# A change to a kernel

A Trainium2 kernel in raw Bass for eight cores. Each change is traced through the code before it is run; then its result is given, and at the end why.

## The inputs

The reference program's inputs, by name, type and shape, before any split over the cores:

~~~text
L0_attn_a_x: float32 [2, 2048, 256]
L0_attn_a_wq: float32 [256, 48]
L0_attn_a_wk: float32 [256, 48]
L0_attn_a_wv: float32 [256, 256]
L0_attn_a_wo: float32 [256, 256]
L0_attn_a_head_dirs: float32 [16, 3]
L0_attn_a_scale: float32 [1]
L0_attn_b_w_qkv: float32 [768, 256]
L0_attn_b_b_qkv: float32 [768]
L0_attn_b_w_out: float32 [256, 256]
L0_attn_b_b_out: float32 [256]
L0_ffn_router_w: float32 [256, 8]
L0_ffn_router_b: float32 [8]
L0_ffn_expert_w: float32 [8, 256, 256]
L0_ffn_expert_b: float32 [8, 256]
~~~

## The kernel

This version passes the check below. Parts that the changes do not touch are left out, as marked.

~~~python
from contextlib import ExitStack
import numpy as np
import concourse.bass as bass
from concourse import mybir
F32 = mybir.dt.float32
BF16 = mybir.dt.bfloat16
ALU = mybir.AluOpType
ACT = mybir.ActivationFunctionType
AX = mybir.AxisListType.X
ds = bass.ds
P = 128
N_CORES = 8
B, T, C, H = 2, 2048, 256, 16
HD = C // H
KC = C // P
NT = T // P
CH = 4
NCH = NT // CH
CW = CH * P
NE = 8
CORES_PER_BATCH = N_CORES // B
OWN = T // CORES_PER_BATCH
OWN_TILES = OWN // P
CHUNK_STEPS = 3
LN_EPS = 1e-5
MASKED = -1e30
BANK = 512
A_TERMS = [(0, 0), (0, 1), (0, 2), (1, 0), (1, 1), (2, 0)]
# ... lines 29 to 34 stand in the diff
NORMALISE_AT = 14
CLIP = 1.0 - 1e-7
POWER = -3.2
PAIRS = NT // 2
BY_PE = (5, 7, 9, 11, 13, 15)
RING = 5
ONE8, TWO8 = 0x38, 0x40
class Linked:
    def __init__(self, eng, sem, base=0):
        self.eng, self.sem, self.base, self.n = eng, sem, base, 0
    def __call__(self, ins):
        self.n += 1
        ins.then_inc(self.sem, 1)
        self.eng.wait_ge(self.sem, self.base + self.n)
def hybrid_kernel(nc, io):
    with ExitStack() as whole:
        def sb(name, shape, dt=F32, ctx=whole):
            return ctx.enter_context(nc.sbuf_tensor(name, shape, dt))
        def ps(name, shape, dt=F32, ctx=whole):
            return ctx.enter_context(nc.psum_tensor(name, shape, dt))
        VO = sb("VO", [P, H, NT, HD])
        STATS = sb("STATS", [P, 2, NT])
        MEAN, RS = STATS[:, 0, :], STATS[:, 1, :]
        identf = sb("identf", [P, P])
        X = sb("X", [P, NT, C])
        own_out = X[:, CH:CH + OWN_TILES, :]
        parts_a = {s: nc.dram_tensor(f"parts_a_{s}", [H, len(A_TERMS), A_D, T], BF16).ap() for s in "qk"}
        parts_b = {s: nc.dram_tensor(f"parts_b_{s}", [H, 3, HD, T], BF16).ap() for s in "qk"}
# ... lines 63 to 65 left out
        def chunk_stats(link, n, scratch):
# ... lines 67 to 76 left out
            link(nc.vector.tensor_scalar(RS[:, ds(n * CH, CH)], meanvar[:, :, 1], LN_EPS, None, ALU.add))
# ... lines 78 to 80 left out
        def rstd_stage(name):
            with ExitStack() as ctx:
                rooted = ctx.enter_context(nc.semaphore(name + "_rooted"))
                with nc.Block() as block:
                    @block.scalar
                    def _(act):
                        nc.scalar.activation(RS[:], RS[:], ACT.Sqrt).then_inc(rooted, 1)
                    @block.vector
                    def _(dve):
                        dve.wait_ge(rooted, 1)
                        nc.vector.reciprocal(RS[:], RS[:])
        def load_stage():
            with ExitStack() as ctx:
# ... lines 94 to 97 left out
                with nc.Block() as block:
                    @block.sync
                    def _(sp):
                        for c in range(NCH):
                            sp.dma_start(X[:, c * CH:(c + 1) * CH, :],
                                         io["x"][c * CW:(c + 1) * CW].rearrange("(t p) c -> p t c", p=P)).then_inc(x_in[c], 16)
                        sp.dma_start(identf[:], io["ident"]).then_inc(consts_in, 16)
                        sp.wait_ge(consts_in, 16)
                    @block.vector
                    def _(dve):
# ... lines 108 to 110 left out
        def project_a_stage():
            with ExitStack() as ctx:
                def sem(name):
                    return ctx.enter_context(nc.semaphore("pa_" + name))
# ... lines 115 to 131 left out
                with nc.Block() as block:
                    @block.sync
                    def _(sp):
                        sp.dma_start(wqk[:], io["wqk"].rearrange("(k p) n -> p k n", p=P)).then_inc(weights_in, 16)
                        sp.dma_start(wv[:], io["wv"].rearrange("(k p) n -> p k n", p=P)).then_inc(weights_in, 16)
                        sp.dma_start(spread[:], io["spread"]).then_inc(weights_in, 16)
                        sp.dma_start(qscale[:], io["qscale"]).then_inc(weights_in, 16)
                        n_store = 2 * len(A_TERMS)
                        for c in range(0, NCH):
                            sp.wait_ge(split, c * 3 + 3)
                            for s, half in (("q", 0), ("k", 1)):
                                for j, terms in enumerate(A_TERMS):
                                    src = part[terms[half]][64 * half:64 * half + 64, :]
                                    dst = parts_a[s][0:H, j, :, ds(c * CW, CW)]
                                    sp.dma_start(dst, src).then_inc(stored, 16)
                        sp.wait_ge(stored, NCH * n_store * 16)
                    @block.vector
                    def _(dve):
# ... lines 150 to 154 left out
                        for n in range(NCH):
# ... lines 156 to 160 left out
                            for t in range(CH):
                                dst = VO[:, :, n * CH + t, :]
                                nc.vector.tensor_copy(dst, psV[:, t, :].rearrange("p (h d) -> p h d", h=H)).then_inc(v_taken, 1)
# ... lines 164 to 168 left out
                    def _(act):
# ... lines 170 to 186 left out
                    def _(pe):
                        def turn(n):
                            pe.wait_ge(xnT_ready, n)
                            for t in range(CH):
                                pe.wait_ge(normed, n * CH + (t + 1))
                                for k in range(KC):
                                    last = nc.tensor.transpose(psT[:, k, t * P:(t + 1) * P], xn[:, t, k * P:(k + 1) * P], identf[:])
# ... lines 194 to 205 left out
                            pe.wait_ge(q_taken, n + 1)
                            pe.wait_ge(z_taken, n * 3)
                            nc.tensor.matmul(psZ[:], spread[:], qk3[:], start=True, stop=True).then_inc(z_ready, 1)
                            pe.wait_ge(v_taken, n * CH)
                            for t in range(CH):
                                for k in range(KC):
                                    last = nc.tensor.matmul(psV[:, t, :], tokens[:, k, t * P:(t + 1) * P], wv[:, k, :],
                                                            start=(k == 0), stop=(k == KC - 1))
                            last.then_inc(v_ready, 1)
        def head_out(head):
            return VO[:, ds(head, 1), :, :].rearrange("p a (m j) d -> p (a m) j d", j=CH)
        def times_values(acc, strip, values, weights, first_tile, stop):
            m0 = max(0, -(-(first_tile - strip) // CH))
            if m0 >= CH:
                return None
            moving = weights.rearrange("p (m j n) -> p m j n", j=CH, n=P)[:, m0:, strip, :]
            return nc.tensor.matmul(acc[32 * strip:32 * strip + 32, m0 * P:BANK], values, moving,
                                    start=stop[0], stop=stop[1], skip_group_check=True)
        def attention_a_stage():
# ... lines 225 to 230 stand in the diff
                    return ctx.enter_context(nc.semaphore("aa_" + name))
                q1 = [sb(f"aa_q1_{i}", [P, T], BF16, ctx=ctx) for i in range(2)]
                k1 = [sb(f"aa_k1_{i}", [P, T], BF16, ctx=ctx) for i in range(2)]
                q2 = [sb(f"aa_q2_{i}", [P, T], BF16, ctx=ctx) for i in range(2)]
# ... lines 235 to 242 stand in the diff
                mrest = sb("aa_mrest", [P, NT], ctx=ctx)
                mparts = sb("aa_mparts", [P, P], BF16, ctx=ctx)
                zeros = sb("aa_zeros", [P, NT], ctx=ctx)
                word = sb("aa_word", [P, 1], ctx=ctx)
                mrow = sb("aa_mrow", [3 * NT, P], BF16, ctx=ctx)
                u = sb("aa_u", [P, BANK], ctx=ctx)
                rsum = sb("aa_rsum", [P, CH, CH], ctx=ctx)
                ps1 = [ps(f"aa_ps1_{i}", [P, BANK], ctx=ctx) for i in range(RING1)]
                ps2 = [ps(f"aa_ps2_{i}", [P, BANK], ctx=ctx) for i in range(RING2)]
                acc = ps("aa_acc", [P, BANK], ctx=ctx)
                psT = ps("aa_psT", [P, CH, P], ctx=ctx)
# ... lines 254 to 260 stand in the diff
                pv_done = sem("pv_done")
                split = sem("split")
                m_turned, m_row, m_in = sem("m_turned"), sem("m_row"), sem("m_in")
                v_copied, acc_copied = sem("v_copied"), sem("acc_copied")
                u_turned, normalised = sem("u_turned"), sem("normalised")
                summed, max_steps, clear_steps = sem("summed"), sem("max_steps"), sem("clear_steps")
                max_links, split_links = CH, 5
                def all_steps(eng, step):
                    for head in range(H):
                        step(head, head % 2, head // 2)
                def at_first(s):
                    return s == 0
                def has_head(s, n):
                    return s + n < H
# ... lines 275 to 307 stand in the diff
                        for s in range(H - 4, H):
                            step(s, s % 2, s // 2)
# ... lines 310 to 326 stand in the diff
                            dve.wait_ge(summed, head + 1)
                            nc.vector.tensor_tensor(head_out(head), u_view[:, :, :, 0:HD],
                                                    rsum[:].unsqueeze(3).broadcast_to([P, CH, CH, HD]),
                                                    ALU.mult).then_inc(normalised, 1)
# ... lines 331 to 338 stand in the diff
                            steps = Linked(dve, max_steps, head * max_links)
                            for c in range(1, CH):
                                steps(nc.vector.tensor_tensor(pmax[:, 0, CH * c:], pmax[:, 0, CH * c:], pmax[:, c, CH * c:], ALU.max))
                            dve.wait_ge(split, head * split_links)
                            steps(nc.vector.tensor_scalar(negmax[:], pmax[:, 0, :], -1.0, None, ALU.mult))
                        maxima(0)
                        maxima(1)
                        def step(s, par, half):
                            before = None if at_first(s) else s - 1
                            if has_head(s, 2):
                                maxima(s + 2, before)
                            else:
                                normalise(before)
                        all_steps(dve, step)
# ... lines 353 to 365 stand in the diff
                            nc.gpsimd.tensor_copy(vst[par][:, :, 0:HD], src).then_inc(v_copied, 1)
                        def split_max(head):
                            pool.wait_ge(max_steps, head * max_links + max_links)
                            pool.wait_ge(m_turned, head)
                            high, mid, low = (mparts[:, i * NT:(i + 1) * NT] for i in range(3))
                            steps = Linked(pool, split, head * split_links)
                            steps(nc.gpsimd.tensor_tensor(high, negmax[:], zeros[:], ALU.add))
                            steps(nc.gpsimd.tensor_tensor(mrest[:], negmax[:], high, ALU.subtract))
                            steps(nc.gpsimd.tensor_tensor(mid, mrest[:], zeros[:], ALU.add))
                            steps(nc.gpsimd.tensor_tensor(mrest[:], mrest[:], mid, ALU.subtract))
                            steps(nc.gpsimd.tensor_tensor(low, mrest[:], zeros[:], ALU.add))
                        copy_values(0, 0)
                        split_max(0)
                        split_max(1)
                        def step(s, par, half):
                            if has_head(s, 1):
                                if not at_first(s):
# ... lines 383 to 388 stand in the diff
                    @block.scalar
                    def _(act):
                        def copy_acc(head):
                            act.wait_ge(pv_done, head * NT + NT)
                            act.wait_ge(u_turned, head)
                            nc.scalar.activation(u[:], acc[:], ACT.Copy).then_inc(acc_copied, 1)
                        def copy_max_row(head):
                            act.wait_ge(m_turned, head + 1)
                            act.wait_ge(m_in, head * 16)
                            nc.scalar.activation(mrow[:], psM[0:3 * NT, :], ACT.Copy).then_inc(m_row, 1)
                        copy_max_row(0)
                        def step(s, par, half):
                            for n, (i, c0, c1) in enumerate(units2):
                                if i == 1 and units2[n - 1][0] == 0 and not at_first(s):
                                    copy_acc(s - 1)
                                if i == TURN_MAX_AT + 1 and units2[n - 1][0] == TURN_MAX_AT and has_head(s, 1):
                                    copy_max_row(s + 1)
                                act.wait_ge(ready2, s * n2 + (n + 1))
                                if not (at_first(s) and i < pt_bufs):
                                    act.wait_ge(pv_done, s * NT + (i + 1 - pt_bufs))
                                base = c1 - BANK
                                nc.scalar.activation(pt[i % pt_bufs][:, c0:c1], ps2[(s * n2 + n) % RING2][:, c0 - base:],
                                                     ACT.Exp).then_inc(exped, 1)
                        all_steps(act, step)
                        copy_acc(H - 1)
# ... lines 414 to 447 stand in the diff
                                last = mm or last
                            last.then_inc(pv_done, 1)
                            return last
                        def turn_out(head):
                            pe.wait_ge(acc_copied, head + 1)
                            for m in range(CH):
                                last = nc.tensor.transpose(psT[:, m, :], u[:, m * P:(m + 1) * P], identf[:])
                            last.then_inc(u_turned, 1)
                        def turn_max(head):
                            pe.wait_ge(split, head * split_links + split_links)
                            nc.tensor.transpose(psM, mparts[:], identb[:]).then_inc(m_turned, 1)
                        for g in range(2):
                            pe.wait_ge(in1[g], 32)
                            for n in range(n1):
                                scores1(g, g, n)
                        turn_max(0)
                        def step(s, par, half):
                            pe.wait_ge(in2[par], half * 32 + 32)
                            pe.wait_ge(m_in, s * 16 + 16)
                            n = columns = 0
                            for m, (i, c0, c1) in enumerate(units2):
                                columns += c1 - c0
                                share = n1 * columns // sum(b - a for _, a, b in units2) if has_head(s, 2) else 0
# ... lines 471 to 476 left out
                                if m == last_unit[i]:
# ... lines 478 to 491 left out
                            for i in range(NT - LAG, NT):
                                product(s, par, i)
                        all_steps(pe, step)
                        pe.wait_ge(normalised, H - 1)
                        turn_out(H - 1)
        def out_project_stage(name, w_name, b_name, load_next, n_chunks):
            with ExitStack() as ctx:
                def sem(n):
                    return ctx.enter_context(nc.semaphore(f"{name}_{n}"))
# ... lines 501 to 511 left out
                with nc.Block() as block:
                    @block.sync
                    def _(sp):
                        sp.dma_start(w[:], io[w_name].rearrange("(k p) n -> p k n", p=P)).then_inc(w_in, 16)
                        if b_name:
                            sp.dma_start(bias[:], io[b_name]).then_inc(w_in, 16)
                        load_next(sp)
                    if by_head:
                        @block.scalar
                        def _(act):
# ... lines 522 to 529 left out
                    def _(pe):
                        def front(c):
# ... lines 532 to 536 left out
                            for t in range(CH):
                                for k in range(KC):
                                    last = nc.tensor.transpose(psT[par][:, k, t * P:(t + 1) * P], gathered[par][:, t, k * P:(k + 1) * P], identf[:])
# ... lines 540 to 557 left out
                    def _(dve):
# ... lines 559 to 564 left out
                        def back(c):
                            link = Linked(dve, stat_steps, c * (CHUNK_STEPS + (1 if b_name else 0)))
                            x_chunk = X[:, c * CH:(c + 1) * CH, :]
                            if b_name:
                                link(nc.vector.tensor_tensor(x_chunk, x_chunk, bias[:].unsqueeze(1).broadcast_to([P, CH, C]), ALU.add))
                            dve.wait_ge(y_ready, c + 1)
                            nc.vector.tensor_tensor(x_chunk, psY[c % 2][:], x_chunk, ALU.add).then_inc(added, 1)
# ... lines 572 to 579 left out
        def ffn_weights(name, ctx):
# ... lines 581 to 586 left out
            def load(sp):
                for k in range(KC):
                    sp.dma_start(ew[:, k, :, :], io["expert_w"][:, k * P:(k + 1) * P, :].rearrange("e p d -> p e d")).then_inc(w_in, 16)
                sp.dma_start(eb[:], io["expert_b"]).then_inc(w_in, 16)
                sp.dma_start(rw[:], io["router_w"].rearrange("(k p) n -> p k n", p=P)).then_inc(w_in, 16)
                sp.dma_start(rb[:], io["router_b"]).then_inc(w_in, 16)
                sp.dma_start(countdown[:], io["countdown"]).then_inc(w_in, 16)
            return (ew, eb, rw, rb, countdown, w_in), load
        def ffn_stage(name, weights, n_chunks, stats_after):
            ew, eb, rw, rb, countdown, w_in = weights
            HALF = NE // 2
            with ExitStack() as ctx:
                def sem(n):
                    return ctx.enter_context(nc.semaphore(f"{name}_{n}"))
# ... lines 601 to 616 left out
                logits_ready, shifted, exped = sem("logits_ready"), sem("shifted"), sem("exped")
# ... lines 618 to 628 left out
                with nc.Block() as block:
                    @block.scalar
                    def _(act):
# ... lines 632 to 634 left out
                        def chunk(n, par, more):
                            act.wait_ge(shifted, n + 1)
                            nc.scalar.activation(prob[:], logit[:], ACT.Exp).then_inc(exped, 1)
# ... lines 638 to 645 left out
                    def _(pe):
                        pe.wait_ge(w_in, 96)
                        def turn(n):
                            for t in range(CH):
                                pe.wait_ge(normed, n * CH + (t + 1))
                                for k in range(KC):
                                    last = nc.tensor.transpose(psT[:, k, t * P:(t + 1) * P], xn[:, t, k * P:(k + 1) * P], identf[:])
# ... lines 653 to 663 left out
                        def chunk(n, par, more):
# ... lines 665 to 673 left out
                            for t in range(CH):
                                last = nc.tensor.transpose(psG[:, t, :], gate[:, t, :], identf[:])
# ... lines 676 to 689 left out
                    def _(dve):
# ... lines 691 to 695 left out
                        def route(n):
                            link = Linked(dve, router_steps, n * router_links)
                            dve.wait_ge(logits_ready, n + 1)
                            link(nc.vector.tensor_tensor(logit[:], psL, over_tokens(rb[:]), ALU.add))
                            link(nc.vector.tensor_reduce(top[:], logit[:], AX, ALU.max))
                            nc.vector.tensor_tensor(logit[:], logit[:], over_experts(top[:]), ALU.subtract).then_inc(shifted, 1)
                            dve.wait_ge(exped, n + 1)
                            link(nc.vector.tensor_reduce(total[:], prob[:], AX, ALU.add))
                            link(nc.vector.reciprocal(total[:], total[:]))
                            link(nc.vector.tensor_tensor(prob[:], prob[:], over_experts(total[:]), ALU.mult))
                            link(nc.vector.tensor_reduce(top[:], prob[:], AX, ALU.max))
                            link(nc.vector.tensor_tensor(hit[:], prob[:], over_experts(top[:]), ALU.is_equal))
                            link(nc.vector.tensor_tensor(hit[:], hit[:], over_tokens(countdown[:]), ALU.mult))
                            link(nc.vector.tensor_reduce(top[:], hit[:], AX, ALU.max))
# ... lines 710 to 712 left out
                        def chunk(n, more):
                            route(n)
                            link = Linked(dve, x_steps, n * x_links)
                            for u in range(units):
                                t, half = u // 2, u % 2
                                if u == 2:
                                    dve.wait_ge(bias_ready, n + 1)
                                    x_chunk = X[:, ds(n * CH, CH), :]
                                    link(nc.vector.tensor_tensor(x_chunk, psB[:], x_chunk, ALU.add))
                                dve.wait_ge(e_ready, n * units + (u + 1))
                                x_tile = X[:, ds(n * CH + t, 1), :].rearrange("p a n -> p (a n)")
                                for e in range(HALF):
                                    g = half * HALF + e
                                    link(nc.vector.scalar_tensor_tensor(x_tile, psE[u % 2][:, e, :], gate[:, t, g:g + 1],
                                                                        x_tile, ALU.mult, ALU.add))
# ... lines 728 to 734 left out
        def project_b_stage():
            with ExitStack() as ctx:
                def sem(name):
                    return ctx.enter_context(nc.semaphore("pb_" + name))
# ... lines 739 to 761 left out
                with nc.Block() as block:
                    @block.sync
                    def _(sp):
                        sp.dma_start(w[:], io["w_qkv"].rearrange("(k p) n -> p k n", p=P)).then_inc(w_in, 16)
                        sp.dma_start(bias[:], io["b_qkv"]).then_inc(w_in, 16)
                        for n in range(NCH):
                            for i, made in enumerate((high, mid, low)):
                                sp.wait_ge(made, n + 1)
                                for blk in range(HB):
                                    side, heads = "qk"[blk // 2], (blk % 2) * (H // 2)
                                    dst = parts_b[side][heads:heads + H // 2, i, :, ds(n * CW, CW)]
                                    sp.dma_start(dst, part[i][:, blk, :]).then_inc(stored, 16)
                        sp.wait_ge(stored, NCH * n_stores * 16)
                    @block.scalar
                    def _(act):
                        def beside(front, back):
                            if front is not None:
# ... lines 779 to 781 left out
                            if back is not None:
# ... lines 783 to 788 left out
                            if front is not None:
# ... lines 790 to 792 left out
                            if back is not None:
# ... lines 794 to 797 left out
                    def _(pool):
# ... lines 799 to 802 left out
                    def _(pe):
                        pe.wait_ge(w_in, 32)
                        def beside(front, back):
                            if front is not None:
                                n = front
                                pe.wait_ge(v_taken, n * CH)
                                for t in range(CH):
                                    pe.wait_ge(normed, n * CH + (t + 1))
                                    for k in range(KC):
                                        last = nc.tensor.transpose(psT[:, k, t * P:(t + 1) * P], xn[:, t, k * P:(k + 1) * P], identf[:])
                                last.then_inc(turned, 1)
                                pe.wait_ge(xnT_ready, n + 1)
                                for t in range(CH):
# ... lines 816 to 820 left out
                                    if t == 1 and back is not None:
# ... lines 822 to 829 left out
                        def turn_units(n, par):
                            pe.wait_ge(unit_ready, n + 1)
                            pe.wait_ge(rested, n)
                            for blk in range(HB):
                                for t in range(CH):
                                    last = nc.tensor.transpose(psR[:, blk, t * P:(t + 1) * P], qk[par][:, t, blk * P:(blk + 1) * P], identf[:])
# ... lines 836 to 838 left out
                    def _(dve):
                        dve.wait_ge(w_in, 32)
                        def beside(front, back):
                            if front is not None:
# ... lines 843 to 846 left out
                            if back is not None:
                                m = back
                                unit_vectors(m, qk[back % 2])
                            if front is not None:
                                dve.wait_ge(unit_turned, max(front - 1, 0))
                                for t in range(CH):
                                    dve.wait_ge(qk_ready, n * CH + (t + 1))
                                    nc.vector.tensor_tensor(qk[front % 2][:, t, :], psQK[t % 2][:], bias[:, 0:2 * C], ALU.add).then_inc(qk_taken, 1)
                            if back is not None:
# ... lines 856 to 858 left out
                            if front is not None:
                                dve.wait_ge(v_ready, n + 1)
                                for t in range(CH):
                                    dst = VO[:, :, front * CH + t, :]
                                    nc.vector.tensor_tensor(dst, psV[:, t, :].rearrange("p (h d) -> p h d", h=H),
                                                            bias[:, 2 * C:].rearrange("p (h d) -> p h d", h=H), ALU.add).then_inc(v_taken, 1)
                        def unit_vectors(n, qk):
# ... lines 866 to 868 left out
                            nc.vector.tensor_reduce(norm[:], square[:].rearrange("p t (h d) -> p (t h) d", d=HD), AX, ALU.add).then_inc(summed, 1)
# ... lines 870 to 876 left out
        def attention_b_stage():
            UNIT = 2 * BANK
            per_tile, per_pair = T // UNIT, 2 * T // UNIT
            n_units = NT * per_tile
            q_runs = [(0, 3), (1, 2), (2, 1)]
            k_runs = [3, 2, 1]
            K1 = HD * sum(terms for _, terms in q_runs)
            K2 = K1 + 1
            bank_parts = [(tile, c) for tile in BY_PE for c in range(0, T, BANK)]
            runs = [tiles for p in range(PAIRS) for tiles in [[i for i in (2 * p, 2 * p + 1) if i not in BY_PE]] if tiles]
            run_of = {i: r for r, tiles in enumerate(runs) for i in tiles}
            run_after = {p: [r for r, tiles in enumerate(runs) if tiles[0] // 2 == p] for p in range(PAIRS)}
# ... lines 889 to 891 left out
            squares = early + [(c, c + pair_cols) for c in range(PAIRS * beside_clips, NT * T, pair_cols)]
            squares_of = [next(k + 1 for k, (_, c1) in enumerate(squares) if c1 >= (p + 1) * pair_cols) for p in range(PAIRS)]
            with ExitStack() as ctx:
                def sem(name):
                    return ctx.enter_context(nc.semaphore("ab_" + name))
                f = sb("ab_f", [P, NT, T], ctx=ctx)
                spare = [X[:, NT // 2 + CH * i:NT // 2 + CH * (i + 1), :].rearrange("p t c -> p (t c)").bitcast(BF16) for i in range(2)]
                qs = [sb("ab_qs", [P, T], BF16, ctx=ctx)[:], spare[0]]
                ks = [sb("ab_ks", [P, T], BF16, ctx=ctx)[:], spare[1]]
                neg = sb("ab_neg", [P, NT, T], mybir.dt.uint8, ctx=ctx)
# ... lines 902 to 904 left out
                vst = sb("ab_vst", [P, NT, 32], ctx=ctx)
# ... lines 906 to 908 left out
                ncol = sb("ab_ncol", [P, NT], ctx=ctx)
                psC = ps("ab_psC", [P, RING, BANK], ctx=ctx)
                psX = [ps(f"ab_psX{i}", [P, BANK], ctx=ctx) for i in range(2)]
                sums = ps("ab_sums", [P, 4, P], ctx=ctx)
                acc, psT = sums[:, 0, :], sums[:, 1, :]
                rcol = sums[:, 2, 0:NT]
# ... lines 915 to 928 left out
                def number(head, kind, n):
                    return (2 * head + (kind == "numerators")) * n_units + n
                def bank_of(unit, a):
                    return (2 * unit + a) % RING
                def pieces(unit):
                    first = bank_of(unit, 0)
                    return [(0, 2, psC[:, first:first + 2, :])] if first + 1 < RING else [(0, 1, psC[:, first:, :]), (1, 2, psC[:, 0:1, :])]
                def place_of(n):
                    return f[:, n // per_tile, n % per_tile * UNIT:(n % per_tile + 1) * UNIT].rearrange("p (a n) -> p a n", n=BANK)
                def flat(first, last):
                    return f[:, first:last + 1, :].rearrange("p a t -> p (a t)")
                with nc.Block() as block:
                    @block.sync
                    def _(sp):
                        def load(head):
                            row = 0
                            for part, terms in q_runs:
                                src = parts_b["q"][head:head + 1, part].broadcast_to([terms, HD, T])
                                sp.dma_start(qs[head % 2][row:row + terms * HD, :], src).then_inc(stacks_in[head % 2], 16)
                                row += terms * HD
                            row = 0
                            for terms in k_runs:
                                src = parts_b["k"][head:head + 1, 0:terms].rearrange("a e d t -> (a e d) t")
                                sp.dma_start(ks[head % 2][row:row + terms * HD, :], src).then_inc(stacks_in[head % 2], 16)
                                row += terms * HD
                        sp.wait_ge(cleared, 2)
                        load(0)
                        load(1)
                        for h in range(2, H):
                            sp.wait_ge(c_ready, number(h - 1, "cosines", 0))
                            load(h)
                    @block.tensor
                    def _(pe):
                        def unit(head, kind, n):
                            this = number(head, kind, n)
                            i, q0 = n // per_tile, n % per_tile * UNIT
                            rows = K1 if kind == "cosines" else K2
                            for a in range(2):
# ... lines 967 to 970 left out
                                cols = ds(q0 + a * BANK, BANK)
                                last = nc.tensor.matmul(out, ks[head % 2][0:rows, i * P:(i + 1) * P],
                                                        qs[head % 2][0:rows, cols], start=True, stop=kind == "cosines")
                                if kind == "numerators":
                                    last = nc.tensor.matmul(out, two8, neg8[:, i, cols], start=False, stop=True)
                            last.then_inc(c_ready, 1)
                        def cosines(head, p, some=range(per_pair)):
                            if p == 0:
                                pe.wait_ge(stacks_in[head % 2], (head // 2 + 1) * n_loads)
                            for m in some:
                                unit(head, "cosines", p * per_pair + m)
                        def numerators(head, p):
                            pe.wait_ge(neg_ready, head * NT + 2 * p + 2)
                            for m in range(per_pair):
                                unit(head, "numerators", p * per_pair + m)
                        def minus_half_angle(head, k):
# ... lines 987 to 992 left out
                            nc.tensor.matmul(psX[k % 2][:], per_right[:], f[:, i, c:c + BANK], start=True, stop=False)
                            nc.tensor.matmul(psX[k % 2][:], minus_one[:], neg8[:, i, c:c + BANK], start=False,
                                             stop=True).then_inc(part_ready, 1)
                        def products(head, p):
# ... lines 997 to 999 left out
                            for i in (2 * p, 2 * p + 1):
                                for j in range(OWN_TILES):
                                    last = nc.tensor.matmul(sums[32 * j:32 * j + 32, 0, :], vst[:, i, :], f[:, i, j * P:(j + 1) * P],
                                                            start=(i == 0), stop=(i == NT - 1), skip_group_check=True)
# ... lines 1004 to 1006 left out
                        for h in range(H):
# ... lines 1008 to 1026 left out
                            nc.tensor.transpose(psT, u[:], identf[:]).then_inc(u_turned, 1)
                    @block.vector
                    def _(dve):
# ... lines 1030 to 1032 left out
                        for stack in ks:
                            nc.vector.memset(stack[K1:K1 + 32, :], -1.0)
                        for stack in qs:
                            nc.vector.memset(stack[K1:K1 + 32, :], 1.0)
                        nc.vector.tensor_scalar(minus_one[:], identf[:], -1.0, None, ALU.mult)
                        nc.vector.tensor_scalar(per_right[:], identf[:], 2.0 / float(np.pi), None, ALU.mult)
                        nc.vector.tensor_scalar(two[:], identf[:], TWO8, None, ALU.mult).then_inc(cleared, 1)
                        def clip_cosines(head, p):
                            if head > 0:
                                dve.wait_ge(pv_done, (head - 1) * PAIRS + p + 1)
                            for n in range(p * per_pair, (p + 1) * per_pair):
                                dve.wait_ge(c_ready, number(head, "cosines", n) + 1)
                                for a, b, cosine in pieces(number(head, "cosines", n)):
                                    last = nc.vector.tensor_scalar(place_of(n)[:, a:b, :], cosine, CLIP, -CLIP, ALU.min, ALU.max)
                                last.then_inc(c_taken, 1)
                        def pair_signs(head, p):
                            dve.wait_ge(c_taken, number(head, "cosines", (p + 1) * per_pair))
                            nc.vector.tensor_scalar(neg[:, 2 * p:2 * p + 2, :], f[:, 2 * p:2 * p + 2, :], 0.0, ONE8,
                                                    ALU.is_lt, ALU.mult).then_inc(neg_ready, 2)
                        def tangents(head, p):
                            dve.wait_ge(rooted, head * PAIRS + p + 1)
                            for n in range(p * per_pair, (p + 1) * per_pair):
                                dve.wait_ge(c_ready, number(head, "numerators", n) + 1)
                                for a, b, numerator in pieces(number(head, "numerators", n)):
# ... lines 1057 to 1064 left out
                        def scale_values(head, p):
                            tiles = slice(2 * p, 2 * p + 2)
                            link = Linked(dve, scale_steps, (head * PAIRS + p) * scale_links)
                            dve.wait_ge(f_ready, head * NT + 2 * p + 2)
# ... lines 1069 to 1106 left out
                    def _(pool):
                        for h in range(1, H):
                            for k, (c0, c1) in enumerate(squares):
                                pool.wait_ge(neg_ready, h * NT + 2 * min(k + 1, PAIRS))
                                cols = flat(0, NT - 1)[:, c0:c1]
                                nc.gpsimd.tensor_tensor(cols, cols, cols, ALU.mult).then_inc(squared, 1)
                    @block.scalar
                    def _(act):
# ... lines 1115 to 1127 left out
                        def log_part(head, k):
# ... lines 1129 to 1132 left out
                            nc.scalar.activation(f[:, i, c:c + BANK], psX[k % 2][:], ACT.Ln, bias=1.0,
                                                 scale=-float(np.pi)).then_inc(part_logged, 1)
                        def power(head, i):
                            if i in BY_PE:
                                act.wait_ge(part_logged, head * n_bank_parts + (BY_PE.index(i) + 1) * T // BANK)
# ... lines 1138 to 1141 left out
                        for h in range(H):
                            for p in range(PAIRS):
                                root_pair(h, p)
                            for p in range(PAIRS):
                                act.wait_ge(c_taken, number(h, "numerators", (p + 1) * per_pair))
# ... lines 1147 to 1162 left out
        def own_first_stage():
            with ExitStack() as ctx:
# ... lines 1165 to 1169 left out
                with nc.Block() as block:
                    @block.sync
                    def _(sp):
                        sp.dma_start(own[:], io["own"]).then_inc(own_in, 16)
                    @block.vector
                    def _(dve):
# ... lines 1176 to 1182 left out
                        for c in range(1, NCH):
                            rows, stats = chunk(c)
                            mine = own[:, c:c + 1]
                            nc.vector.copy_predicated(first_stats, mine.unsqueeze(2).broadcast_to([P, 2, CH]), stats)
                            link(nc.vector.copy_predicated(first, mine.broadcast_to([P, CW * C // P]), rows))
                            nc.vector.copy_predicated(stats, mine.unsqueeze(2).broadcast_to([P, 2, CH]), kept_stats[:])
                            link(nc.vector.copy_predicated(rows, mine.broadcast_to([P, CW * C // P]), kept[:].rearrange("p t n -> p (t n)")))
        def out_project_and_ffn(out_name, w_name, b_name, ln_name, ffn_name, n_chunks, stats_after):
            with ExitStack() as ctx:
                weights, load = ffn_weights(ffn_name, ctx)
                out_project_stage(out_name, w_name, b_name, load, n_chunks)
# ... lines 1194 to 1205 left out
        with ExitStack() as ctx:
            out_done = ctx.enter_context(nc.semaphore("out_done"))
            with nc.Block() as block:
                @block.sync
                def _(sp):
                    sp.dma_start(io["out"].rearrange("(t p) c -> p t c", p=P), X[:, 0:OWN_TILES, :]).then_inc(out_done, 16)
                    sp.wait_ge(out_done, 16)
def device_inputs(inputs):
# ... lines 1214 to 1227 left out
    row, col = np.indices((P, P))
    upper = np.where(col > row, MASKED, 0.0).astype(f)
    lower = np.where(row > col, MASKED, 0.0).astype(f)
    spread_over = lambda a: np.ascontiguousarray(np.broadcast_to(a, (P, a.size)))
    shared = {
        "wqk": wqk, "wv": g["L0_attn_a_wv"], "wo": g["L0_attn_a_wo"],
        "spread": spread, "qscale": qscale, "ident": np.eye(P, dtype=f), "masks": np.stack([upper, lower]),
# ... lines 1235 to 1241 left out
    for core in range(N_CORES):
# ... lines 1243 to 1247 left out
def program(nc, arrays):
    io = {n: nc.dram_tensor(f"in_{n}", a.shape, mybir.dt.from_np(a.dtype), kind="ExternalInput").ap()
          for n, a in arrays.items()}
    io["out"] = nc.dram_tensor("out_0", (OWN, C), F32, kind="ExternalOutput").ap()
    hybrid_kernel(nc, io)
def kernel(**inputs):
# ... lines 1254 to 1258 left out
    r = _run(nc, [{f"in_{n}": a for n, a in arrays.items()} for arrays in cores], core_ids=list(range(N_CORES)))
    return np.concatenate([core["out_0"] for core in r.results]).reshape(B, T, C)
~~~

## The check

Each version is built for the chip and then run in the instruction-level simulator with its race detector on. The run must end, and the outputs must be finite and agree with the reference within bounds. A version can fail by a data race, a semaphore race, a deadlock, NaN or inf, wrong values, a read of memory that it has not written, or a refusal by the build. The simulator fills memory that was never written with NaN and refuses most reads of bytes that still belong to an earlier tile.

## Change 1, to the kernel above

~~~diff
--- before.py
+++ after.py
@@ -29,6 +29,7 @@
 A_D = 4
 A_ROWS = A_D * len(A_TERMS)
 A_K = A_ROWS + 3
+SIDE2 = 64
 LAG = 3
 RING1, RING2 = 3, 3
 TURN_OUT_AT, TURN_MAX_AT = 2, 6
@@ -225,6 +226,8 @@
             units1 = [(i, c, min(c + BANK, (i + 1) * P)) for i in range(NT) for c in range(0, (i + 1) * P, BANK)]
             units2 = [(i, max(i * P, c), c + BANK) for i in range(NT) for c in range(0, T, BANK) if c + BANK > i * P]
             n1, n2 = len(units1), len(units2)
+            first_unit = {i: n for n, (i, _, _) in reversed(list(enumerate(units2)))}
+            last_unit = {i: n for n, (i, _, _) in enumerate(units2)}
             pt_bufs = 4
             with ExitStack() as ctx:
                 def sem(name):
@@ -235,8 +238,7 @@
                 k2 = [sb(f"aa_k2_{i}", [P, T], BF16, ctx=ctx) for i in range(2)]
                 pt = [sb(f"aa_pt{i}", [P, T], ctx=ctx) for i in range(pt_bufs)]
                 vst = [sb(f"aa_vst{i}", [P, NT, 32], ctx=ctx) for i in range(2)]
-                masks = sb("aa_masks", [P, 2, P], ctx=ctx)
-                maskb = sb("aa_maskb", [P, 2, P], BF16, ctx=ctx)
+                upper = sb("aa_upper", [P, BANK], ctx=ctx)
                 identb = sb("aa_identb", [P, P], BF16, ctx=ctx)
                 pmax = sb("aa_pmax", [P, CH, NT], ctx=ctx)
                 negmax = sb("aa_negmax", [P, NT], ctx=ctx)
@@ -254,7 +256,7 @@
                 psM = psT[:, 0, :].bitcast(BF16)[:, 0:P]
                 u_view = psT[:].rearrange("p m (j e) -> p m j e", j=CH)
                 masks_in, cleared, consts = sem("masks_in"), sem("cleared"), sem("consts")
-                cleared2 = sem("cleared2")
+                causal = sem("causal")
                 in1, in2 = [sem("in1_0"), sem("in1_1")], [sem("in2_0"), sem("in2_1")]
                 ready1, taken1 = sem("ready1"), sem("taken1")
                 ready2, exped = sem("ready2"), sem("exped")
@@ -275,33 +277,32 @@
                 with nc.Block() as block:
                     @block.sync
                     def _(sp):
-                        sp.dma_start(masks[:], io["masks"].rearrange("m p n -> p m n")).then_inc(masks_in, 16)
                         sp.wait_ge(cleared, 1)
-                        def load(head, q, k, done):
+                        sp.dma_start(upper[:, BANK - P:], io["masks"][0]).then_inc(masks_in, 16)
+                        def load(head, q, k, row, done):
                             for side, dst in (("q", q), ("k", k)):
                                 src = parts_a[side][ds(head, 1)].rearrange("a e r t -> (a e r) t")
-                                sp.dma_start(dst[0:A_ROWS, :], src).then_inc(done, 16)
+                                sp.dma_start(dst[row:row + A_ROWS, :], src).then_inc(done, 16)
                         def load_max(head, par):
                             sp.wait_ge(m_row, head + 1)
-                            sp.dma_start(q2[par][A_ROWS:A_K, :].rearrange("a (t n) -> a t n", n=P), mrow[:]).then_inc(m_in, 16)
+                            sp.dma_start(q2[par][SIDE2 + A_ROWS:SIDE2 + A_K, :].rearrange("a (t n) -> a t n", n=P), mrow[:]).then_inc(m_in, 16)
                         for g in range(2):
-                            load(g, q1[g], k1[g], in1[g])
-                        sp.wait_ge(cleared2, 2)
+                            load(g, q1[g], k1[g], 0, in1[g])
                         for g in range(2):
-                            load(g, q2[g], k2[g], in2[g])
+                            load(g, q2[g], k2[g], SIDE2, in2[g])
                         load_max(0, 0)
                         for g in range(2):
                             sp.wait_ge(ready1, n1 * (g + 1))
-                            load(g + 2, q1[g], k1[g], in1[g])
+                            load(g + 2, q1[g], k1[g], 0, in1[g])
                         def step(s, par, half):
                             if has_head(s, 1):
                                 load_max(s + 1, 1 - par)
                             if has_head(s, 4):
                                 sp.wait_ge(ready1, n1 * (s + 3))
-                                load(s + 4, q1[par], k1[par], in1[par])
+                                load(s + 4, q1[par], k1[par], 0, in1[par])
                             if has_head(s, 2):
                                 sp.wait_ge(ready2, n2 * (s + 1))
-                                load(s + 2, q2[par], k2[par], in2[par])
+                                load(s + 2, q2[par], k2[par], SIDE2, in2[par])
                         for k in range(0, H // 2 - 2):
                             step(k * 2, 0, k)
                             step(k * 2 + 1, 1, k)
@@ -310,17 +311,17 @@
                     @block.vector
                     def _(dve):
                         link = Linked(dve, clear_steps)
-                        for stack in q1 + k1:
-                            nc.vector.memset(stack[:].bitcast(mybir.dt.uint32), 0)
+                        nc.vector.memset(upper[:], 0.0)
+                        for stack in k2:
+                            nc.vector.memset(stack[SIDE2:SIDE2 + A_K, :], 1.0)
                         for v in vst:
                             link(nc.vector.memset(v[:], 0.0))
                             nc.vector.memset(v[:, :, HD], 1.0)
                         nc.vector.memset(mparts[:].bitcast(mybir.dt.uint32), 0)
                         nc.vector.memset(zeros[:], 0.0)
                         nc.vector.memset(rsum[:], 0.0).then_inc(cleared, 1)
+                        nc.vector.tensor_copy(identb[:], identf[:]).then_inc(consts, 1)
                         dve.wait_ge(masks_in, 16)
-                        nc.vector.tensor_copy(maskb[:], masks[:])
-                        nc.vector.tensor_copy(identb[:], identf[:]).then_inc(consts, 1)
                         def normalise(head):
                             dve.wait_ge(u_turned, head + 1)
                             nc.vector.reciprocal(rsum[:], u_view[:, :, :, HD]).then_inc(summed, 1)
@@ -331,8 +332,13 @@
                         def maxima(head, before=None):
                             for n, (i, c0, c1) in enumerate(units1):
                                 dve.wait_ge(ready1, head * n1 + (n + 1))
-                                nc.vector.tensor_reduce(pmax[:, c0 // BANK, i:i + 1], ps1[(head * n1 + n) % RING1][:, 0:c1 - c0], AX,
-                                                        ALU.max).then_inc(taken1, 1)
+                                scores, most = ps1[(head * n1 + n) % RING1][:, 0:c1 - c0], pmax[:, c0 // BANK, i:i + 1]
+                                if c1 == (i + 1) * P:
+                                    step = nc.vector.tensor_tensor_reduce(scores, scores, upper[:, BANK - (c1 - c0):],
+                                                                          1.0, 2 * MASKED, ALU.add, ALU.max, most)
+                                else:
+                                    step = nc.vector.tensor_reduce(most, scores, AX, ALU.max)
+                                step.then_inc(taken1, 1)
                                 if n == NORMALISE_AT and before is not None:
                                     normalise(before)
                             dve.wait_ge(taken1, head * n1 + n1)
@@ -353,13 +359,13 @@
                         normalise(H - 1)
                     @block.gpsimd
                     def _(pool):
-                        for stack in q2 + k2:
-                            last = nc.gpsimd.memset(stack[:].bitcast(mybir.dt.uint32), 0)
-                        last.then_inc(cleared2, 1)
-                        pool.wait_ge(cleared2, 1)
-                        for stack in k2:
-                            last = nc.gpsimd.memset(stack[0:A_K, :], 1.0)
-                        last.then_inc(cleared2, 1)
+                        nothing = nc.gpsimd.to_reg(0.0)
+                        def mask_diagonal(head, i):
+                            unit = head * n2 + first_unit[i]
+                            pool.wait_ge(exped, unit + 1)
+                            block = pt[i % pt_bufs][:, i * P:(i + 1) * P]
+                            nc.gpsimd.affine_select(block, block, [[1, P]], ALU.is_ge, nothing, base=0,
+                                                    channel_multiplier=-1).then_inc(causal, 1)
                         pool.wait_ge(cleared, 1)
                         def copy_values(head, par):
                             src = VO[:, ds(head, 1), :, :].rearrange("p a t d -> p (a t) d")
@@ -383,6 +389,8 @@
                                     pool.wait_ge(pv_done, s * NT)
                                     nc.gpsimd.tensor_tensor(word[:], zeros[:, 0:1], zeros[:, 0:1], ALU.add)
                                 copy_values(s + 1, 1 - par)
+                            for i in range(NT):
+                                mask_diagonal(s, i)
                             if has_head(s, 2):
                                 split_max(s + 2)
                         all_steps(pool, step)
@@ -414,34 +422,27 @@
                     @block.tensor
                     def _(pe):
                         pe.wait_ge(consts, 1)
-                        last_unit = {i: n for n, (i, _, _) in enumerate(units2)}
-                        def masked(out, lhsT, rhs, mask):
-                            if mask is None:
-                                return nc.tensor.matmul(out, lhsT, rhs, start=True, stop=True)
-                            nc.tensor.matmul(out, lhsT, rhs, start=True, stop=False)
-                            cols, m = mask
-                            return nc.tensor.matmul(cols, identb[:], maskb[:, m, :], start=False, stop=True)
                         def scores1(head, par, n):
                             i, c0, c1 = units1[n]
                             number = head * n1 + n
                             if number >= RING1:
                                 pe.wait_ge(taken1, number - RING1 + 1)
-                            out = ps1[number % RING1][:, 0:c1 - c0]
-                            mask = (out[:, c1 - c0 - P:], 0) if c1 == (i + 1) * P else None
-                            masked(out, q1[par][:, i * P:(i + 1) * P], k1[par][:, c0:c1], mask).then_inc(ready1, 1)
+                            nc.tensor.matmul(ps1[number % RING1][:, 0:c1 - c0], q1[par][0:A_ROWS, i * P:(i + 1) * P], k1[par][0:A_ROWS, c0:c1],
+                                             start=True, stop=True).then_inc(ready1, 1)
                         def scores2(head, par, n):
                             i, c0, c1 = units2[n]
                             number = head * n2 + n
                             if number >= RING2:
                                 pe.wait_ge(exped, number - RING2 + 1)
-                            out = ps2[number % RING2][:, c0 - (c1 - BANK):]
-                            mask = (out[:, 0:P], 1) if c0 == i * P else None
-                            masked(out, k2[par][:, i * P:(i + 1) * P], q2[par][:, c0:c1], mask).then_inc(ready2, 1)
+                            rows = slice(SIDE2, SIDE2 + A_K)
+                            nc.tensor.matmul(ps2[number % RING2][:, c0 - (c1 - BANK):], k2[par][rows, i * P:(i + 1) * P], q2[par][rows, c0:c1],
+                                             start=True, stop=True).then_inc(ready2, 1)
                         def product(head, par, i):
                             if i == 0:
                                 pe.wait_ge(v_copied, head + 1)
                                 pe.wait_ge(acc_copied, head)
                             pe.wait_ge(exped, head * n2 + (last_unit[i] + 1))
+                            pe.wait_ge(causal, head * NT + i + 1)
                             last = None
                             for j in range(CH):
                                 mm = times_values(acc, j, vst[par][:, i, :], pt[i % pt_bufs][:], i, (i == 0, i == NT - CH + j))
~~~

### Trace

1. The diff, hunk by hunk.
   - `SIDE2 = 64` is new. `A_ROWS` is 24 and `A_K` is 27.
   - `last_unit` moves up to stage scope, and `first_unit` is new there.
   - `masks` and `maskb` give way to `upper` [P, 512] fp32.
   - `cleared2` gives way to `causal`.
   - SP: the mask load waits for `cleared`. q2/k2 loads go to rows 64:88, and the max row goes to 88:91.
   - DVE setup: memsets of q1/k1 go, memsets of `upper` and `k2[64:91]` come, and `identb` is copied before the mask wait.
   - DVE `maxima`: diagonal units use `tensor_tensor_reduce` in place on ps1.
   - Pool: q2/k2 memsets go. `mask_diagonal` uses `affine_select` on pt, sixteen per head, before `split_max(s + 2)`.
   - PE: the mask matmuls go, operands shrink to rows 0:24 and 64:91, and `product` waits on `causal`.

2. Are all rows that PE now reads written? For scores1, `q1[par][0:A_ROWS]` and `k1[par][0:A_ROWS]` are 24 rows, and `load(..., 0, in1[g])` writes all 24 of both. PE waits `in1[g]` >= 32. For scores2, rows 64:88 of q2 and k2 come from `load(..., SIDE2, in2[g])`. Rows 88:91 of q2 come from `load_max`, guarded by `m_in`. Rows 88:91 of k2 keep 1.0 from the DVE memset of `k2[64:91]`. Later loads touch only 64:88, so the ones last through all heads. No row outside these is read, so the removed zero fills are not needed.

3. Is the k2 memset ordered before the DMA that overwrites 64:88? DVE runs it ahead of the rsum memset that raises `cleared`; SP does `sp.wait_ge(cleared, 1)` before any load. The Trainium skill's PSUM page describes VectorE's queue as strict FIFO, and the increment is on a later instruction of that queue with `link` waits between. PE reads after `in2`, whose DMA follows `cleared`. That closes the removal of `cleared2`.

4. `upper`: DVE memsets 512 columns, and SP writes columns 384:512 after `cleared`. DVE waits `masks_in` >= 16 before `maxima(0)`. That DMA was issued after `cleared`, so columns 0:384 are also settled before the first read. `consts` is raised before the `masks_in` wait, and `identb` needs only `identf` from an earlier block. SP waits only for `cleared`, so no cycle arises.

5. The new reduce. Unit i=0 has c0=0, c1=128: in1 is `upper[:, 384:]`, all mask. Unit i=5 has units (0,512) and (512,768): the second has width 256, giving `upper[:, 256:]`, 128 zeros then the mask. Unit i=15 ends with (1536,2048), width 512, all of `upper`. The masked block is always the last 128 columns, the diagonal. `masks[0]` masks `col > row`, and ps1 has queries as rows and keys as columns, which is right. The start value -2e30 is below -1e30, and every row keeps a diagonal entry. Operands: one PSUM input, one SBUF input, and an fp32 PSUM output, allowed by the Trainium skill's PSUM page. The reuse of the bank waits on `taken1`, raised by this instruction, and `pmax` is read after `taken1` reaches `head * n1 + n1`.

6. Does the write into ps1 collide with PE? Each ps1 tile is a [P, 512] fp32 bank, and unit n reuses it at n+3 only after `taken1` reaches n+1. PE's next writes go to other banks.

7. Row tiles on PE: scores1 sits at rows 0:24 and scores2 at 64:91. The Trainium skill's TensorE page allows tile starts at 0/32/64/96, and its PSUM page warns against different row tiles in one bank. scores1 writes ps1 only and scores2 writes ps2 only, in separate tensors, so the warning does not apply. The 27-row DVE memset also starts on the quadrant boundary 64.

8. Does the Pool mask hit the right triangle? For ps2, rows are keys and columns are queries. `[[1, P]]` with `channel_multiplier=-1` gives column minus partition; `is_ge` keeps query >= key and fills 0 elsewhere. The old `masks[1]` masked `row > col`, the same set. For i=0, `first_unit` is 0, covering (0,512). For i=5, the first unit is (5, 640, 1024), which holds block 640:768. For i=15 it is (15, 1920, 2048), exactly the block. The wait `exped >= head * n2 + first_unit[i] + 1` therefore covers the bytes changed.

9. Races on pt: later units of the same tile write columns beyond the first unit, disjoint from the block. `product` waits on the last unit's `exped` and on `causal >= head * NT + i + 1`; Pool raises `causal` once per tile in order. ACT refills slot i%4 after `pv_done >= s * NT + i - 3`, which follows that product and hence the mask. At i=4, s=0 the threshold is 1, product 0. Ordered.

10. Deadlock: does delaying `split_max(s + 2)` behind head s's masks close a cycle? Pool step 0 masks 16 tiles of head 0, needing only ACT's exps, then runs split 2. PE's `turn_max(1)` in step 0 wants split 10, given by the prologue. In step s, `turn_max(s + 1)` wants `split_max(s + 1)`, from Pool step s-1. That needs `maxima(s + 1)`, fed by scores1 in PE step s-1, and `m_turned` s+1 from `turn_max(s)`. DVE's wait `split >= head * 5` at head s+2 is met by the same Pool step.

11. The other end: Pool step s waits `pv_done >= s * NT`, the tail products of head s-1. Those need `causal` up to s*16, raised in Pool step s-1 before its split. `copy_values(s)` in step s-1 precedes these masks, so `product(s, par, 0)` gets `v_copied` s+1. Head 14 has no split and head 15 only masks. No cycle is found.

12. Could unmasked exps overflow? Diagonal blocks now take exp of non-causal scores minus the causal maximum. A gap above about 88 would give inf before the select replaces it with 0. The printed lines give no score magnitudes; layer-normed inputs make so large a gap unlikely. It remains the one numerical exposure.

13. Space grows by 2048 - 1024 - 512 = 512 bytes per partition, with no PSUM added.

14. Forecast: no ordering fault, unwritten read or cycle stands. The riskiest new access is Pool's in-place write of pt, closed by the `causal` wait in `product`. What remains is the exp exposure and builder acceptance of the new instructions' forms. A pass is expected.

Verdict before the run: it passes the check (chance of passing: 79 in 100).

### Result

The version passed the check. It also gave the right result on a Trainium2 chip.

## Why change 1 passed

A near version failed with a data race:

~~~text
RaceCondition: Single-core race (core 0)
WRITE(aa_masked_scores) without proper synchronization with prior op WRITE(aa_masked_scores) which is DVE instruction #105, but this WRITE is only synchronized with DVE instructions through #104.
[cut]
~~~

From that version to this one:

~~~diff
--- before.py
+++ after.py
@@ -240,5 +240,4 @@
                 vst = [sb(f"aa_vst{i}", [P, NT, 32], ctx=ctx) for i in range(2)]
                 upper = sb("aa_upper", [P, BANK], ctx=ctx)
-                masked_scores = sb("aa_masked_scores", [P, BANK], ctx=ctx)
                 identb = sb("aa_identb", [P, P], BF16, ctx=ctx)
                 pmax = sb("aa_pmax", [P, CH, NT], ctx=ctx)
@@ -336,5 +335,5 @@
                                 scores, most = ps1[(head * n1 + n) % RING1][:, 0:c1 - c0], pmax[:, c0 // BANK, i:i + 1]
                                 if c1 == (i + 1) * P:
-                                    step = nc.vector.tensor_tensor_reduce(masked_scores[:, 0:c1 - c0], scores, upper[:, BANK - (c1 - c0):],
+                                    step = nc.vector.tensor_tensor_reduce(scores, scores, upper[:, BANK - (c1 - c0):],
                                                                           1.0, 2 * MASKED, ALU.add, ALU.max, most)
                                 else:
~~~

The easiest place to break was the output of `tensor_tensor_reduce`, which the change must put somewhere. Here it goes back into `ps1[(head * n1 + n) % RING1]`, with `RING1` = 3. Consecutive units write different banks. A bank returns at number n+3; before refilling it, PE does `pe.wait_ge(taken1, number - RING1 + 1)`, that is n+1, which the reduce of unit n raises. DVE then waits for that matmul through `ready1`. So the earlier DVE write is ordered before the later one through PE.

The near version wrote one scratch, `masked_scores[:, 0:c1 - c0]`. Units 0 to 3 each end on the diagonal, so successive reduces wrote overlapping columns. Unit 1 waits only for its own matmul, which needs `consts`, not `taken1`. The message reports a write not ordered after the write of #105, only after #104. The pair is likely units 0 and 1, with #104 likely the `identb` copy that raises `consts`; the message does not name them.

The deciding rule comes from the message: a second DVE write to the same bytes needs a semaphore path from the first or an explicit drain between them, and queue order does not supply either. The Trainium skill's VectorE page measures stale same-engine reads, but no such write pair. The near version on a chip: not run.

The trace in hindsight. The forecast was right. Step 5 decided it with "The reuse of the bank waits on `taken1`, raised by this instruction", and step 6 recounts that wait as n+1 for number n+3. They state the PE side; the DVE write that follows is covered through `ready1`. Step 10 takes the place of scores1 in PE's step from lines left out. The result settles the builder's acceptance of the new instructions. For the inputs run, it also settles step 12's doubt about exp before the select; other inputs: not run.

To carry over. When a fused reduce on VectorE must also write a full-size result, check what orders that write after the previous write of the same bytes: a ring slot re-guarded through another engine's wait does, a single scratch with no wait does not.
